# A change to a kernel

A Trainium2 kernel in raw Bass. Each change is traced through the code before it is run; then its result is given, and at the end why.

## The inputs

The reference program's inputs, by name, type and shape:

~~~text
x: float32 [32, 64, 1024]
itok_B_0_15: int32 [32]
itok_B_0_2: int32 [32]
itok_B_3_7: int32 [32]
L0_cond_weights: float32 [16, 64, 64]
L1_cond_weights: float32 [16, 64, 64]
L2_cond_W: float32 [1024, 1024]
L2_cond_lora_A: float32 [5, 1024, 32]
L2_cond_lora_B_w: float32 [1024, 32]
L3_cond_weight: float32 [8, 1024, 1024]
~~~

## The kernel

This version passes the check below. Parts that the changes do not touch are left out, as marked.

~~~python
import contextlib
import functools
import itertools
import numpy as np
import concourse.bass as bass
from concourse import mybir
F32 = mybir.dt.float32
F32R = mybir.dt.float32r
I32 = mybir.dt.int32
ALU = mybir.AluOpType
ACT = mybir.ActivationFunctionType
AX = mybir.AxisListType
P = 128
B, T, D = 32, 64, 1024
NC_, NL, R, NA = 16, 5, 32, 8
KT = D // P
PAIRS = B // 2
CH = 4
CT = B * T // CH
CB = B // CH
CP = PAIRS // CH
OPERANDS = 6
SLOTS = B // 2 + NA // 2
SURE = B // 2
ENDS = SURE - 1
LOOK = 2
RAW = 4
SEL = 4
RING = 12
UNIT = 2 * D
HALF = KT // 2
# ... lines 32 to 47 left out
def constants():
# ... lines 49 to 57 left out
    eye = np.concatenate([np.eye(P), np.concatenate([np.eye(T)] * 2)], axis=1).astype(np.float32)
    return consts, eye
def build(nc, xt, indices, w0t, w1, wt, lora_a, lora_b, w3t, plan_c, eye_c, out):
# ... lines 61 to 72 left out
    raw = sb("raw", [P, RAW, D], F32)
    stage_at = at[0]
    stage = sb("stage", [P, 2, D], F32)
    st_at = at[0]
    st = sb("st", [P, 2, 2, P], F32R)
    eye = sb("eye", [P, P + T], F32)
# ... lines 79 to 84 left out
    last_row = raw[:, 0, :]
    asked = sb("asked", [B, B], I32)
    mix_tab = stage[:, 0, :]
    w1_s, w0_s = stage[:, 1, 0:D // 2], stage[:, 1, D // 2:D]
    by_parity = lambda ap: ap.rearrange("p g (c e n) -> p g c e n", e=2, n=T)
    mix_tab_of = lambda rows, e: by_parity(mix_tab[rows, :].rearrange("p (g n) -> p g n", g=2))[:, :, :, e, :]
    b_split = sb("b_split", [P, D], F32R, offset=stage_at + 4 * D)
    low = sb("low", [P, CT], F32, offset=st_at)
# ... lines 93 to 97 left out
    b_diff = sb("b_diff", [P, CT], F32R, offset=b_at)
    low_split = sb("low_split", [P, 2, CT], F32R, offset=b_at + 4 * CT)
    assert b_at + 4 * 3 * CT <= ring_at
    tiles_of = lambda half: slice(HALF, KT) if half == 1 else slice(0, HALF)
    cols_of = lambda half: slice(D // 2, D) if half == 1 else slice(0, D // 2)
    chunk = lambda c: slice(CT * c, CT * (c + 1))
    four = lambda ap: ap.rearrange("p (k n) -> p k n", k=HALF)
    ring_f = sb("ring_f", [P, RING * UNIT], F32, offset=ring_at)
    def out_block(half, c):
        return xT[:, tiles_of(half), chunk(c)]
    w_slot = lambda w: (1, 0, 2, 1, 2, 1)[w]
    x_slot = lambda n: (3, 4, 5, 3, 4, 5, 3, 4, 5, 4, 3, 4, 5, 3)[n]
    hi_of = lambda q: four(ring[:, 2 * UNIT * q:2 * UNIT * q + UNIT])
    lo_of = lambda q: four(ring[:, 2 * UNIT * q + UNIT:2 * UNIT * (q + 1)])
    raw_of = lambda q: four(ring_f[:, 2 * UNIT * q + UNIT:2 * UNIT * (q + 1)])
    both_of = lambda q: ring[:, 2 * UNIT * q:2 * UNIT * (q + 1)].rearrange("p (t k n) -> p t k n", t=2, k=HALF)
    kw = four(raw[:, 0:2, :].rearrange("p a n -> p (a n)"))
    stg = four(raw[:, 2:4, :].rearrange("p a n -> p (a n)"))
    b_raw = raw[:, 0, :]
    b_less = raw[:, 1, 0:CT]
    leaf_b_raw = raw[:, 1, CT:CT + 2 * P]
# ... lines 119 to 126 stand in the diff
    first_unit = [as_leaf_w(ring[:, D // 2 * n:D // 2 * (n + 1)]) for n in range(4)]
    a22_r = four(ring[:, UNIT:2 * UNIT])
    quarter_r = lambda o, i: a22_r[:, 2 * (i - 1):2 * i, 2 * P * (o - 1):2 * P * o]
    LEAF_RAW = {"A11": (1, 1), "A12": (1, 2), "A21": (2, 1), "A22": (2, 2),
                "S1": (2, 2), "S2": (2, 2), "S3": (2, 1), "S4": (1, 2)}
    leaf_w_raw = lambda name: quarter(*LEAF_RAW[name])
    sel_part = lambda n: leaf_sel[:, n, :, :]
    leaf_w = {"A11": (sel_part(0), quarter_r(1, 1)), "S1": (sel_part(1), sel_part(2)), "A12": (sel_part(3), sel_part(4)),
              "S2": (sel_part(5), quarter_r(2, 2)), "S3": (first_unit[2], quarter_r(2, 1)),
              "S4": (first_unit[3], quarter_r(1, 2)), "A22": (first_unit[0], first_unit[1])}
    block4 = lambda i, j: t4_of(j - 1)[:, 2 * (i - 1):2 * i, :]
    leaf_x_raw = {"B11": block4(1, 1), "T1": block4(1, 1), "T3": block4(1, 2), "B21": block4(2, 1), "T4": block4(2, 1),
                  "B22": block4(2, 2), "T2": block4(2, 2)}
    LEAF_UNITS = {"B11": 10, "T1": 11, "B21": 6, "T3": 7, "T2": 8, "B22": 9, "T4": 2}
    x_parts = lambda u: [ring[:, UNIT * u + D * n:UNIT * u + D * (n + 1)].rearrange("p (k n) -> p k n", k=2) for n in range(2)]
    leaf_x = {name: x_parts(u) for name, u in LEAF_UNITS.items()}
    LEAF = (("L1", "A11", "B11"), ("L5", "S1", "T1"), ("L2", "A12", "B21"), ("L6", "S2", "T2"), ("L3", "S4", "B22"),
            ("L7", "S3", "T3"), ("L4", "A22", "T4"))
    nth = lambda order, name: order.index(name) + 1
# ... lines 146 to 152 stand in the diff
    ps_low = ps[2]
    l2_banks = [ps[i][:, j, :] for i in (0, 1, 3) for j in range(2)]
    NB = len(l2_banks)
    LEAF_AT = 4 * HALF
    def ps_l2(phase, j, o):
        return l2_banks[(HALF * (2 * phase + j) + o) % NB]
    ps_x, ps_y, ps_z = ([l2_banks[(LEAF_AT + 2 * n + o) % NB] for o in range(2)] for n in range(3))
    def bank_free(n):
        for name, first, count in (("c11", 0, KT), ("u3", KT, KT), ("R11", LEAF_AT, 2), ("R21", LEAF_AT + 2, 2),
                                   ("R12", LEAF_AT + 4, 2), ("c12", LEAF_AT + NB, KT)):
            if first <= n - NB < first + count:
                return s(name), n - NB - first + 1
    def nth_bank(phase, j, o):
        return HALF * (2 * phase + j) + o + (NB if phase == 2 else 0)
# ... lines 167 to 169 left out
    END_COLS = (slice(0, 512), slice(512, 768), slice(768, D))
    def end_acc(p, part):
        return (acc(p)[:, 0, :], acc(p)[:, 1, 0:256], acc(1 - p)[:, 1, 256:512])[part]
    TAIL = (slice(768, 896), slice(896, D))
    def tail_ps(p, half):
        return (acc(p)[:, 1, 0:128], acc(1 - p)[:, 1, 0:128])[half]
# ... lines 176 to 188 left out
    at_event = {e: n + 1 for n, e in enumerate(events)}
    x_last = [("low", 0, 3), ("low", 1, 3), ("C11", 0, 3), ("C11", 1, 3), ("P6", 0, 3), ("P7", 0, 3), ("P6", 1, 3), ("P7", 1, 3),
              ("C22", 0, 1), ("low", 2, 3), ("C12", 0, 3), ("C22", 1, 1), ("low", 3, 3), ("C12", 1, 3)]
    x_before = lambda n: {8: ("L5", 0, 1), 9: ("L3", 0, 1), 10: ("L7", 0, 1), 11: x_last[9], 12: x_last[8],
# ... lines 193 to 199 stand in the diff
        if name not in sem:
            sem[name] = nc.alloc_semaphore(name)
        return sem[name]
    def wait_l2(eng, event):
        eng.wait_ge(s("l2"), at_event[event])
    def x3_split(slot, k, start, n):
        at_slot = 2 * P * (slot % 2) + start
        return aT[:, 0, k, at_slot:at_slot + n]
    def r_tile(h):
        return aT[:, 1, 2 * h:2 * h + 2, :].rearrange("p k n -> p (k n)")
    tab = aT[:, 1, HALF:KT, :].rearrange("p k (c n) -> p (k c) n", n=P)
# ... lines 211 to 217 stand in the diff
        return ps_low[:, :, :].rearrange("p a (j t n) -> p (a j) t n", t=2, n=P)[:, :, part, :]
    def of_batch(ap, h):
        return ap.rearrange("p (j h n) -> p j h n", h=2, n=T)[:, :, h, :]
# ... lines 221 to 226 left out
    def ring_place(eng, word, field):
        return nc.s_assert_within(eng.snap(get(word, field) * (HALF * UNIT)), 0, (RING - HALF) * UNIT)
    def head(eng, i, lo, hi):
        return eng.value_load(plan[0:1, i:i + 1], min_val=lo, max_val=hi)
# ... lines 231 to 233 left out
    def end_slot(eng, n_slots):
        more = eng.snap(n_slots & (SURE - 1))
        m = within(eng, more + ENDS, ENDS, SLOTS - 1)
        half = within(eng, ((more + 1) >> 1) + ENDS // 2, ENDS // 2, (SLOTS - 1) // 2)
        return m, half, *(eng.value_load(plan[0:1, bass.ds(m + (HEAD - back), 1)], min_val=0, max_val=2 ** WORD - 1)
                          for back in range(2))
    def within(eng, value, lo, hi):
        return nc.s_assert_within(eng.snap(value), lo, hi)
    def out_part(row, part, rows=slice(0, T)):
        return out[bass.ds(row, 1), rows, END_COLS[part]].rearrange("a t d -> (a t) d")
# ... lines 244 to 250 stand in the diff
                if n >= 3:
                    wait_l2(sp, x_before(n))
                sp.dma_start(raw_of(x_slot(n)), x_block(half, c)).then_inc(s(f"x_in{n}"), 16)
            def load_w(w, out_half, in_half):
                if w >= 3:
                    wait_l2(sp, w_last[w_before(w)])
                sp.dma_start(raw_of(w_slot(w)), w_block(out_half, in_half)).then_inc(s(f"w_in{w}"), 16)
            def load_stg(half, c):
                sp.dma_start(stg, x_block(half, c)).then_inc(s("stg"), 16)
            def load_kw(src):
                sp.dma_start(kw, src).then_inc(s("kw"), 16)
            def load_keep(c):
                sp.dma_start(keep, x_block(2, c)).then_inc(s("keep"), 16)
            for k in range(HALF):
                one = slice(k, k + 1)
                sp.dma_start(raw_of(w_slot(0))[:, one, :], w_block(1, 1)[:, one, :]).then_inc(s(f"w_in0_{k}"), 16)
                if k:
                    sp.dma_start(raw_of(x_slot(0))[:, one, :], x_block(1, 0)[:, one, :]).then_inc(s(f"x_in0_{k}"), 16)
# ... lines 269 to 272 left out
            sp.dma_start(a_raw, lora_a).then_inc(s("stg"), 16)
            load_x(2, 2, 0)
            sp.dma_start(b_raw, lora_b).then_inc(s("kw"), 16)
            load_w(1, 1, 2)
            sp.dma_start(w1t, w_block(2, 1)).then_inc(s("w1t"), 16)
            sp.dma_start(w2t, w_block(1, 1)).then_inc(s("w2t"), 16)
            def load_later(half, c):
                sp.dma_start(later, x_block(half, c)).then_inc(s("later"), 16)
            sp.wait_ge(s("b_split"), 4)
            sp.wait_ge(s("leaf_b"), 3)
            load_kw(w_block(2, 2))
            load_x(3, 2, 1)
            load_keep(2)
# ... lines 286 to 322 stand in the diff
                    sp.wait_ge(s("w_lo"), n * KT + (t + WBASE - RAW + 1))
                    src = w3t[bass.ds(e, 1), t * P:(t + 1) * P, :].rearrange("a p (q n) -> p (a q) n", q=2)
                    sp.dma_start(adapter_raw(t), src).then_inc(s(f"raw{t % RAW}"), 16)
            def first_adapters(k, t0):
                e = head(sp, ADAPTER + k, 0, NA - 1)
                for t in range(t0, t0 + HALF):
                    if k == 0 and t < RAW:
                        sp.wait_ge(s("x_lo"), HALF * (12 if t < 2 else 14))
                    else:
                        sp.wait_ge(s("w_lo"), KT * k + t + WBASE - RAW + 1)
                    src = w3t[bass.ds(e, 1), t * P:(t + 1) * P, :].rearrange("a p (q n) -> p (a q) n", q=2)
                    sp.dma_start(adapter_raw(t), src).then_inc(s(f"raw{t % RAW}"), 16)
# ... lines 335 to 400 left out
        def _(pool):
            pool.wait_ge(s("eye"), 16)
            as_f32 = lambda ap: ap.bitcast(F32)
            def adapter_eyes(t0, n):
                for t in range(t0, t0 + HALF):
                    pool.wait_ge(*adapter_loaded(t, n))
                    q, col = divmod(P * t, D // 2)
                    dst = adapter_raw(t)[:, q, col:col + P]
                    pool.tensor_tensor(dst, dst, eye[:, 0:P], ALU.add).then_inc(s("a_eye"), 1)
            def slot_lo(i, word, tiles=(0, KT)):
# ... lines 411 to 413 left out
                for h in range(2):
                    pool.wait_ge(s("s_hi"), before_it + h + 1)
                    pool.tensor_tensor(x3_split(i, ks, P + h * T, T), xT[:, ks, bass.ds(which[h] * T, T)],
                                       as_f32(x3_split(i, ks, h * T, T)), ALU.subtract).then_inc(s("s_lo"), 1)
# ... lines 418 to 432 left out
            def mixers_last(word):
                cs = [pool.value_load(toks[0:1, 0, bass.ds(b, 1)], min_val=0, max_val=NC_ - 1) for b in batches(word)]
                def whole(rows, c, cols):
                    one = as_f32(tab[rows, bass.ds(c, 1), :]).rearrange("p c n -> p (c n)")
                    return pool.tensor_tensor(last_mix[rows, cols], one[:, 0:T], one[:, T:P], ALU.add)
# ... lines 438 to 443 left out
                with pool.Else():
                    whole(slice(0, P), cs[0], slice(0, T)).then_inc(s("end_st"), 3)
            def w_eyes(dst, name):
# ... lines 447 to 456 stand in the diff
            pool.wait_ge(s("plan"), 1)
            pool.memset(last_mix[:, :], 0.0).then_inc(s("zeroed"), 1)
            adapter_eyes(0, 0)
# ... lines 460 to 483 left out
                for i in range(ENDS, SLOTS - 1):
                    nested.enter_context(pool.If(n_slots > i + 1))
                    earlier, word = step(i, earlier, word)
# ... lines 487 to 493 stand in the diff
            act.dma_start(cells[:, 0:C_SIZE], plan_c).then_inc(s("consts"), 16)
            as_f32 = lambda ap: ap.bitcast(F32)
            def w_hi(w, src, ks=slice(0, HALF)):
                act.activation(hi_of(w_slot(w))[:, ks, :], src[:, ks, :], ACT.Copy).then_inc(s("w_hi"), ks.stop - ks.start)
            def x_hi(n, src, ks=slice(0, HALF)):
                act.activation(hi_of(x_slot(n))[:, ks, :], src[:, ks, :], ACT.Copy).then_inc(s("x_hi"), ks.stop - ks.start)
            halves = (slice(0, 2), slice(2, HALF))
            def w_loaded(w):
                act.wait_ge(s(f"w_in{w}"), 16)
                for ks in halves:
                    w_hi(w, raw_of(w_slot(w)), ks)
            def x_loaded(n):
                act.wait_ge(s(f"x_in{n}"), 16)
                for ks in halves:
                    x_hi(n, raw_of(x_slot(n)), ks)
            def x_from(n, src, name, value):
                act.wait_ge(s(name), value)
                if src is not None:
                    wait_l2(act, x_before(n))
                for ks in halves:
                    x_hi(n, raw_of(x_slot(n)) if src is None else src, ks)
            def select(pair, leaf=None):
                if leaf:
                    wait_l2(act, leaf)
                elif pair >= SEL:
                    wait_l2(act, ("low", (pair - SEL) // CP, (pair - SEL) % CP))
                for h in range(2):
                    b = 2 * pair + h
                    l = act.value_load(toks[0:1, 1, b:b + 1], min_val=0, max_val=NL - 1)
                    act.activation(a_sel[:, pair % SEL, :, h, :, :].rearrange("p k t r -> p k (t r)"),
                                   as_f32(a_tab[:, bass.ds(l, 1), :, :, :].rearrange("p l k t r -> p (l k) (t r)")),
                                   ACT.Copy).then_inc(s("a_sel"), 1)
# ... lines 526 to 531 left out
            def low_highs(c):
                j = c % 2
                act.wait_ge(s("low_sum"), c + 1)
                if c >= 2:
                    wait_l2(act, ("L4" if j == 0 else "L3", 0, 1))
# ... lines 537 to 539 left out
            def copy_out(event, phase, j, dst, name, os=range(HALF)):
                for o in os:
                    wait_l2(act, (event, j, o))
                    act.activation(dst[:, o, :], ps_l2(phase, j, o), ACT.Copy).then_inc(s(name), 1)
            t1 = lambda j, os=range(HALF): copy_out("P1", 0, j, out_block(2, j), "t1", os)
            c11 = lambda j, os=range(HALF): copy_out("C11", 0, j, out_block(1, j), "c11", os)
            u2 = lambda j, os=range(HALF): copy_out("P6", 1, j, out_block(1, j + 2), "u2", os)
            u3 = lambda j, os=range(HALF): copy_out("P7", 1, j, out_block(2, j + 2), "u3", os)
            def seed(j, os):
                for o in os:
                    act.wait_ge(s("t1"), HALF * j + o + 1)
                    act.wait_ge(*bank_free(nth_bank(1, j, o)))
                    act.activation(ps_l2(1, j, o), out_block(2, j)[:, o, :], ACT.Copy).then_inc(s("seed"), 1)
# ... lines 553 to 557 left out
            def leaf_x_hi(name, before, sum_of=None):
                wait_l2(act, before)
                if sum_of is None:
                    act.wait_ge(s("T4"), 2 if name == "B22" else 1)
                else:
                    act.wait_ge(s("leaf_x"), in_leaf_x(sum_of))
                act.activation(leaf_x[name][0], leaf_x_raw[name], ACT.Copy).then_inc(s("leaf_x_hi"), 1)
# ... lines 565 to 573 left out
            def w_from(w, src, name, value):
                act.wait_ge(s(name), value)
                if w >= 3 and src is not None:
                    wait_l2(act, w_last[w_before(w)])
                for ks in halves:
                    w_hi(w, raw_of(w_slot(w)) if src is None else src, ks)
            first_two, last_two = (0, 1), (2, 3)
            act.wait_ge(s("w_in0_0"), 16)
            act.activation(hi_of(w_slot(0))[:, 0, P:], raw_of(w_slot(0))[:, 0, P:], ACT.Copy).then_inc(s("w_hi_off"), 1)
            act.wait_ge(s("A11"), 1)
            act.activation(hi_of(w_slot(0))[:, 0, 0:P], raw_of(w_slot(0))[:, 0, 0:P], ACT.Copy).then_inc(s("w_hi"), 1)
            for k in range(1, HALF):
                one = slice(k, k + 1)
                act.wait_ge(s("A11"), k + 1)
                w_hi(0, raw_of(w_slot(0)), one)
                act.wait_ge(s(f"x_in0_{k}"), 16)
                act.wait_ge(s("x_hi"), k)
                x_hi(0, raw_of(x_slot(0)), one)
            x_loaded(1)
            act.wait_ge(s("stg"), in_stg("a"))
# ... lines 594 to 600 left out
            act.wait_ge(s("kw"), 16)
            act.activation(b_split[:, :], b_raw, ACT.Copy, scale=0.5).then_inc(s("b_split"), 1)
            w_loaded(1)
            t1(0)
# ... lines 605 to 612 left out
            t1(1, first_two)
            for pair in range(4, 7):
                select(pair)
            c11(0, first_two)
            select(7)
            x_loaded(3)
            c11(0, last_two)
# ... lines 620 to 681 stand in the diff
                act.activation(dst, adapter_raw(t), ACT.Copy).then_inc(s("w_hi"), 1)
            wait_l2(act, ("C22", 1, 1))
            for t in range(HALF):
                adapter_hi(t, in_two(unit(KT + t, 0)), 0)
# ... lines 686 to 712 left out
            for t in range(HALF, HALF + 2):
                adapter_hi(t, in_two(unit(t - HALF, 0)), 0)
            act.wait_ge(s("c12"), 2 * HALF)
            slot_hi(0, word, (HALF, KT))
            for t in range(HALF + 2, KT):
                adapter_hi(t, in_two(unit(t - HALF, 0)), 0)
            slot_hi(1, slot_word(act, 1))
            act.wait_ge(s("mix_twice"), 2)
# ... lines 721 to 752 left out
            def last(p):
# ... lines 754 to 756 left out
                act.wait_ge(s("w_lo"), end_adapter)
# ... lines 758 to 772 left out
            for i in range(ENDS):
                earlier, word = step(i, earlier, word)
                if i == LOOK:
                    end_mixed, half, end_word, ahead = end_slot(act, n_slots)
                    odd, end_row = act.snap(end_mixed & 1), batches(end_word)[0]
                    end_steps = within(act, end_mixed * KT + BEFORE3, KT * ENDS, KT * SLOTS + BEFORE3)
                    end_stored = within(act, half * 32, 32 * (ENDS // 2), 16 * SLOTS)
# ... lines 780 to 789 left out
        def _(dve):
            as_f32 = lambda ap: ap.bitcast(F32)
            dve.wait_ge(s("x_in0_0"), 16)
            dve.tensor_copy(hi_of(x_slot(0))[:, 0, :], raw_of(x_slot(0))[:, 0, :]).then_inc(s("x_hi"), 1)
            dve.wait_ge(s("eye"), 16)
            def plus_eye(n):
# ... lines 796 to 798 left out
                dve.tensor_tensor(v, v, eye[:, P:P + T].unsqueeze(1).to_broadcast([P, NC_ // 2, T]), ALU.add)\
                   .then_inc(s("w01i"), 1)
            def mix_twice():
                dve.wait_ge(s("mix_tab"), 2)
                for e in range(2):
                    own, other = slice(T * e, T * (e + 1)), slice(T * (1 - e), T * (2 - e))
                    dve.tensor_copy(mix_tab_of(other, e), mix_tab_of(own, e)).then_inc(s("mix_twice"), 1)
            def w_lo(w, src, ks=slice(0, HALF)):
                dve.wait_ge(s("w_hi"), HALF * w + ks.stop)
                q = w_slot(w)
                dve.tensor_tensor(lo_of(q)[:, ks, :], src[:, ks, :], as_f32(hi_of(q)[:, ks, :]), ALU.subtract)\
                   .then_inc(s("w_lo"), ks.stop - ks.start)
            def x_lo(n, src=None, ks=slice(0, HALF)):
                dve.wait_ge(s("x_hi"), HALF * n + ks.stop)
                q = x_slot(n)
                src = raw_of(q) if src is None else src
                dve.tensor_tensor(lo_of(q)[:, ks, :], src[:, ks, :], as_f32(hi_of(q)[:, ks, :]), ALU.subtract)\
                   .then_inc(s("x_lo"), ks.stop - ks.start)
            halves = (slice(0, 2), slice(2, HALF))
            def w_los(w, src):
                for ks in halves:
                    w_lo(w, src, ks)
            def x_los(n, src=None):
                for ks in halves:
# ... lines 823 to 837 stand in the diff
                else:
# ... lines 839 to 854 stand in the diff
                dve.wait_ge(s("leaf_w_hi"), in_w_hi(name))
                hi, lo = leaf_w[name]
                dve.tensor_tensor(lo, leaf_w_raw(name), as_f32(hi), ALU.subtract).then_inc(s("leaf_w"), 1)
            def leaf_w_first():
                leaf_w_lo("A22")
                dve.wait_ge(s("leaf_w"), in_leaf_w("lo A22"))
                leaf_w_sum("S1", quarter(2, 1), quarter(2, 2), ALU.add)
                leaf_w_lo("S1")
# ... lines 863 to 872 stand in the diff
            def leaf_x_sum(name, a, b, op, after):
                dve.wait_ge(s("leaf_x"), in_leaf_x(after))
                dve.tensor_tensor(leaf_x_raw[name], a, b, op).then_inc(s("leaf_x"), 1)
            def leaf_x_lo(name):
                dve.wait_ge(s("leaf_x_hi"), in_x_hi(name))
                hi, lo = leaf_x[name]
                dve.tensor_tensor(lo, leaf_x_raw[name], as_f32(hi), ALU.subtract).then_inc(s("leaf_x"), 1)
            def leaf_add(event, src, other, dst, name, after=None):
                for o in range(2):
                    if after is not None:
                        dve.wait_ge(s(after[0]), after[1] + o)
                    if event is not None:
                        wait_l2(dve, (event, 0, o))
                    dve.tensor_tensor(dst[:, o, :], src[o], other[:, o, :], ALU.add).then_inc(s(name), 1)
            def tiles2(ap):
                return [ap[:, o, :] for o in range(2)]
            def s2():
# ... lines 890 to 917 stand in the diff
                v = low[:, :].rearrange("p (j n) -> p j n", n=P)
                dve.wait_ge(s("low_cols"), c + 1)
                dve.tensor_tensor(v, low_parts_of(0), v, ALU.add).then_inc(s("low_sum"), 1)
            def low_lows(c):
                for h, src in ((0, 0), (1, 2)):
                    dve.wait_ge(s("low_hi"), 5 * c + h + 1)
                    rows = slice(R * src, R * (src + 1))
                    dve.tensor_tensor(of_batch(low_split[2 * R:3 * R, c % 2, :], h), of_batch(low[rows, :], h),
                                      as_f32(of_batch(low_split[rows, c % 2, :], h)), ALU.subtract).then_inc(s("low_lo"), 1)
# ... lines 927 to 929 left out
            def plan_steps():
                used, done = [C_SIZE], [0]
                def cell(*shape):
                    n = int(np.prod(shape))
# ... lines 934 to 958 left out
                def rows(ap, n):
                    return ap.unsqueeze(1).to_broadcast([B, n, ap.shape[1]])
# ... lines 961 to 970 left out
                cnt, half, occurs, key = cell(NA), cell(NA), cell(NA), cell(NA)
# ... lines 972 to 1014 left out
                nth, lo, hi = cell(1), cell(1), cell(1)
# ... lines 1016 to 1071 left out
            def take(n=None):
                for _ in itertools.islice(making, n):
                    pass
            making = plan_steps()
            def diagonal(k):
                dve.wait_ge(s(f"w_in0_{k}"), 16)
                d = raw_of(w_slot(0))[:, k, P * k:P * (k + 1)]
                dve.tensor_tensor(d, d, eye[:, 0:P], ALU.add).then_inc(s("A11"), 1)
            diagonal(0)
            loras = []
            for k in range(HALF):
                one = slice(k, k + 1)
                x_lo(0, None, one)
                if k < HALF - 1:
                    diagonal(k + 1)
                w_lo(0, raw_of(w_slot(0)), one)
# ... lines 1088 to 1094 left out
            x_los(1)
            dve.wait_ge(s("a_tab"), 1)
            dve.tensor_tensor(a_tab[:, :, :, 1, :].rearrange("p l k r -> p (l k) r"), a_raw.rearrange("p (a r) -> p a r", r=R),
                              as_f32(a_tab[:, :, :, 0, :].rearrange("p l k r -> p (l k) r")), ALU.subtract).then_inc(s("a_tab"), 1)
            x_los(2)
# ... lines 1100 to 1104 left out
            w_los(1, raw_of(w_slot(1)))
            dve.wait_ge(s("kw"), 16)
            dve.tensor_tensor(b_less, b_raw[:, cols_of(1)], b_raw[:, cols_of(2)], ALU.subtract).then_inc(s("b_less"), 1)
            dve.tensor_tensor(leaf_b_raw, b_raw[:, 0:2 * P], b_raw[:, 2 * P:4 * P], ALU.subtract).then_inc(s("leaf_b"), 1)
# ... lines 1109 to 1111 left out
            for n, (v, src) in enumerate(((b_split, b_raw), (b_diff, b_less))):
                if n:
                    dve.wait_ge(s("b_split"), 3)
                dve.scalar_tensor_tensor(v[3 * R:, :], src[3 * R:, :], 0.5, as_f32(v[3 * R:, :]),
                                         ALU.mult, ALU.subtract).then_inc(s("b_split"), 1)
            low_lows(0)
            dve.wait_ge(s("leaf_b"), 2)
# ... lines 1119 to 1181 stand in the diff
                for t in range(*tiles):
                    dve.wait_ge(s("w_hi"), n * KT + (WBASE + t + 1))
                    dve.tensor_tensor(in_two(unit_of(t, 1)), adapter_raw(t), as_f32(in_two(unit_of(t, 0))), ALU.subtract)\
                       .then_inc(s("w_lo"), 1)
# ... lines 1186 to 1189 left out
            dve.tensor_tensor(tab[:, :, T:P], mix_tab.rearrange("p (c n) -> p c n", n=T), as_f32(tab[:, :, 0:T]), ALU.subtract)\
               .then_inc(s("tab_lo"), 1)
            n_slots = head(dve, N_SLOTS, SURE, SLOTS)
            def rows_lo(p, r_hi):
                for h in range(2):
                    own, other = slice(h * T, (h + 1) * T), slice((1 - h) * T, (2 - h) * T)
                    dve.wait_ge(s("r_hi"), r_hi + h + 1)
                    dve.tensor_tensor(r_tile(h)[other, :], acc(p)[own, :, :].rearrange("p a n -> p (a n)"),
                                      as_f32(r_tile(h)[own, :]), ALU.subtract).then_inc(s("r_lo"), 1)
            def mixed_sum(p, word, cols, name):
                single = get(word, SINGLE)
                with dve.If(single < 1):
                    for h in range(2):
# ... lines 1203 to 1205 left out
                        dve.tensor_tensor(dst, mixed_ps[h][own, :, :].rearrange("p a n -> p (a n)"), dst, ALU.add)\
                           .then_inc(s(name), 1)
                with dve.Else():
                    for n in range(2):
                        dve.wait_ge(s("cols"), cols + n + 1)
                        dst = stage[0:T, p, 512 * n:512 * (n + 1)]
                        dve.tensor_tensor(dst, mixed_ps[0][0:T, n, :], dst, ALU.add).then_inc(s(name), 1)
            def adapter_part(word, flag, place, tiles):
                with dve.If(get(word, flag) > 0):
                    n = dve.snap(get(word, THIS))
                    off = ring_place(dve, word, place)
                    adapter_lo(tiles, n, lambda t, part: ring[:, bass.ds(off + t % HALF * UNIT + part * D, D)])
# ... lines 1218 to 1238 left out
            for i in range(ENDS):
                earlier, word = step(i, earlier, word)
                if i == LOOK:
                    m, half, _, ahead = end_slot(dve, n_slots)
# ... lines 1243 to 1253 left out
        def _(pe):
# ... lines 1255 to 1263 left out
            def leaf(nth, dst, start, ready=None, extra=()):
                name, w, x = LEAF[nth]
                (w_hi, w_lo), (x_hi, x_lo) = leaf_w[w], leaf_x[x]
                pe.wait_ge(s("leaf_w"), in_leaf_w("lo " + w))
                pe.wait_ge(s("leaf_x"), in_leaf_x("lo " + x))
# ... lines 1269 to 1281 left out
            def main(w, n, dst, o, start, stop, ks=range(HALF)):
                whole_wait = o == 0
                qw, qx = w_slot(w), x_slot(n)
                for k in ks:
                    if whole_wait:
                        pe.wait_ge(s("w_lo"), HALF * w + (k // 2 + 1) * 2)
                        pe.wait_ge(s("x_lo"), HALF * n + (k // 2 + 1) * 2)
# ... lines 1289 to 1294 left out
            def product(w, n, phase, j, start, stop, ready, os=range(HALF)):
                for o in os:
# ... lines 1297 to 1300 left out
                    main(w, n, ps_l2(phase, j, o), o, start, stop).then_inc(s("l2"), 1)
            def low_rank(c, upper, lower):
# ... lines 1303 to 1306 left out
                pe.wait_ge(s("x_lo"), HALF * (max(upper, lower) + 1))
                for j in range(CP):
                    pair = CP * c + j
                    pe.wait_ge(s("a_sel" if c else "a_sel0"), 2 * (pair + 1 - (CP if c else 0)))
# ... lines 1311 to 1325 left out
            def delta1(j, phase, o):
                return delta(b_split, D // 2 + P * o, j, ps_l2(phase, j, o)).then_inc(s("l2"), 1)
            def delta2(j, phase, o, stop=True):
                return delta(b_split, P * o, j, ps_l2(phase, j, o), stop).then_inc(s("l2"), 1)
            w, x = (hi_of(w_slot(0)), lo_of(w_slot(0))), (hi_of(x_slot(0)), lo_of(x_slot(0)))
            for k in range(HALF):
                for a, b in ((0, 0), (0, 1), (1, 0)):
# ... lines 1333 to 1339 left out
                    elif b:
                        pe.wait_ge(s("x_lo"), k + 1)
                    else:
                        pe.wait_ge(s("w_lo"), k + 1)
# ... lines 1344 to 1358 left out
            for j in range(2):
                low_rank(j, j, 2 + j)
                for o in range(HALF):
                    pe.wait_ge(s("t1"), HALF * j + o + 1)
# ... lines 1363 to 1380 left out
            for j in range(2):
# ... lines 1382 to 1394 left out
                for o in range(HALF):
# ... lines 1396 to 1399 left out
                    delta(b_diff, P * o, j, ps_l2(2, j, o)).then_inc(s("l2"), 1)
# ... lines 1401 to 1405 left out
            def products(i, mine, passes, tiles):
                count8, offs, _ = mine
                for k in range(*tiles):
                    if i == 0 and k == HALF:
                        pe.wait_ge(s("s_lo"), 4)
                    pe.wait_ge(s("w_lo"), count8 + (k + 1 + WBASE - KT))
# ... lines 1412 to 1476 left out
            def slot_tail(i, earlier, mine):
                if i:
                    if i > 1:
                        pe.wait_ge(s("staged"), 2 * (i - 1))
                    else:
                        pe.wait_ge(s("low_sum"), CH)
                    mix((i - 1) % 2, earlier, 4 * i, 2 * i)
                slot_part(i, mine, True)
            def end_products(p, passes, part, tiles=(0, KT)):
                count8, offs, _ = end_record
                cols = END_COLS[part]
                for k in range(*tiles):
                    if part == 0:
                        pe.wait_ge(s("w_lo"), count8 + (k + 1 + WBASE - KT))
# ... lines 1491 to 1497 left out
            def last_slot(p):
# ... lines 1499 to 1519 left out
                for half in range(2):
                    pe.wait_ge(s("end_rows"), 3)
                    pe.matmul(tail_ps(p, half), last_mix[:, :], last_row[:, TAIL[half]], start=True, stop=True)\
# ... lines 1523 to 1548 left out
_OUT = (B, T, D)
def kernel(x, itok_B_0_15, itok_B_0_2, itok_B_3_7, L0_cond_weights, L1_cond_weights, L2_cond_W,
# ... lines 1551 to 1553 left out
    lay = np.ascontiguousarray
    consts, eye = constants()
    w0 = np.asarray(L0_cond_weights).transpose(2, 0, 1)
    w1 = np.asarray(L1_cond_weights).transpose(1, 0, 2)
# ... lines 1558 to 1568 stand in the diff
        "plan_c": consts, "eye_c": eye,
    }
    nc = bacc.Bacc("TRN2", target_bir_lowering=False, num_devices=1, dynamic_dma_scratch_size=1024)
# ... lines 1572 to 1575 left out
~~~

## The check

Each version is built for the chip and then run in the instruction-level simulator with its race detector on. The run must end, and the outputs must be finite and agree with the reference within bounds. A version can fail by a data race, a semaphore race, a deadlock, NaN or inf, wrong values, a read of memory that it has not written, or a refusal by the build. The simulator fills memory that was never written with NaN and refuses most reads of bytes that still belong to an earlier tile.

## Change 1, to the kernel above

~~~diff
--- before.py
+++ after.py
@@ -119,8 +119,13 @@
     a_raw = raw[:, 2:4, :].rearrange("p a n -> p (a n)")[:, 0:NL * KT * R]
     w1t, w2t, keep, b11 = out_block(2, 2), out_block(2, 3), out_block(1, 3), out_block(1, 2)
     later = w2t
+    kw_flat, stg_flat = (raw[:, n:n + 2, :].rearrange("p a n -> p (a n)") for n in (0, 2))
+    s1_flat = ring_f[:, (2 * w_slot(4) + 1) * UNIT:(2 * w_slot(4) + 2) * UNIT]
+    flat_block = lambda src, a, half: src[a:a + 1, 2 - half:3 - half].rearrange("a b p k n -> p (a b k n)")
+    diagonal_of = lambda ap: ap.rearrange("p (k m n) -> p (k m) n", k=HALF, n=P)[:, 0:HALF * HALF:HALF + 1, :]
+    eye4 = eye[:, 0:P].unsqueeze(1).to_broadcast([P, HALF, P])
     t4_of = lambda j: out_block(2, j)
-    x8_raw = raw_of(1)
+    x10_raw = raw_of(1)
     a22 = raw_of(0)
     quarter = lambda o, i: a22[:, 2 * (i - 1):2 * i, 2 * P * (o - 1):2 * P * o]
     as_leaf_w = lambda ap: ap.rearrange("p (k n) -> p k n", k=2)
@@ -146,7 +151,7 @@
     in_w_hi = functools.partial(nth, ("A22", "A12", "A11", "S1", "S3", "S2", "S4"))
     in_x_hi = functools.partial(nth, ("B11", "T1", "B21", "T3", "B22", "T2", "T4"))
     in_leaf_w = functools.partial(nth, ("lo A22", "S1", "lo S1", "S3", "S2", "lo A12", "S4", "lo A11", "lo S3", "lo S2", "lo S4"))
-    in_leaf_x = functools.partial(nth, ("lo B11", "T1", "lo T1", "T3", "lo B21", "lo T3", "lo B22", "T2", "lo T2", "T4", "lo T4"))
+    in_leaf_x = functools.partial(nth, ("lo B11", "T1", "T3", "lo T1", "lo B21", "lo T3", "lo B22", "T2", "T4", "lo T2", "lo T4"))
     def unit(g, part):
         return ring[:, g * UNIT + part * D:g * UNIT + (part + 1) * D]
     ps = [nc.alloc_psum_tensor(f"ps{i}", [P, 2, 512], F32) for i in range(4)]
@@ -193,7 +198,7 @@
                           13: x_last[10]}.get(n) or x_last[n - 3]
     w_last = [("P1", 1, 3), ("C11", 1, 3), ("P6", 1, 3), ("P7", 1, 3), ("C22", 1, 1), ("C12", 1, 3)]
     w_before = lambda w: max(v for v in range(w) if w_slot(v) == w_slot(w))
-    IN_STG = ("a", "B12_0", "B12_1", "B11_0 again", "B22_0", "B11_1 again", "B22_1")
+    IN_STG = ("a", "B12_0", "B11_1", "B11_0", "B11_1 again")
     in_stg = lambda name: 16 * (IN_STG.index(name) + 1)
     sem = {}
     def s(name):
@@ -211,7 +216,7 @@
     def in_two(ap):
         return ap.rearrange("p (q n) -> p q n", q=2)
     def adapter_raw(t):
-        return in_two(raw[:, t % RAW, :])
+        return in_two(raw[:, (t + 2) % RAW, :])
     def adapter_loaded(t, n):
         return s(f"raw{t % RAW}"), n * 32 + 16 * (t // RAW + 1)
     def low_parts_of(part):
@@ -244,7 +249,7 @@
     with nc.Block() as block:
         @block.sync
         def _(sp):
-            block_of = lambda src, a, half: src[a:a + 1, 2 - half:3 - half].rearrange("a b k p n -> p (a b k) n")
+            block_of = lambda src, a, half: src[a:a + 1, 2 - half:3 - half].rearrange("a b p k n -> p (a b k) n")
             x_block = lambda half, c: block_of(xt, c, half)
             w_block = lambda out_half, in_half: block_of(wt, 2 - out_half, in_half)
             def load_x(n, half, c):
@@ -286,37 +291,30 @@
             sp.wait_ge(s("a_tab"), 2)
             load_stg(1, 2)
             sp.dma_start(b11, x_block(1, 0)).then_inc(s("b11"), 16)
+            sp.wait_ge(s("seed"), HALF)
+            sp.dma_start(t4_of(0), x_block(2, 0)).then_inc(s("B21_0"), 16)
             wait_l2(sp, ("C11", 1, 3))
             sp.dma_start(a22, w_block(2, 2)).then_inc(s("a22"), 16)
-            sp.wait_ge(s("seed"), HALF)
-            sp.dma_start(t4_of(0), x_block(2, 0)).then_inc(s("B21_0"), 16)
             sp.wait_ge(s("x_lo"), HALF * 6)
             load_keep(3)
             sp.wait_ge(s("w_lo"), HALF * 4)
-            load_later(1, 1)
+            load_later(1, 3)
             sp.wait_ge(s("T4"), 1)
-            load_stg(1, 3)
-            sp.wait_ge(s("T2"), 2)
+            load_stg(1, 1)
+            sp.wait_ge(s("T3"), 2)
             load_later(2, 1)
+            sp.wait_ge(s("T4"), 2)
             sp.wait_ge(s("x_lo"), HALF * 7)
-            sp.wait_ge(s("T4"), 2)
             load_stg(1, 0)
             load_w(4, 1, 1)
             wait_l2(sp, w_last[3])
-            sp.dma_start(x8_raw, x_block(1, 2)).then_inc(s("x_in8"), 16)
+            sp.dma_start(x10_raw, x_block(2, 2)).then_inc(s("x_in10"), 16)
+            sp.wait_ge(s("x_lo"), HALF * 9)
+            load_stg(1, 1)
             load_x(9, 1, 2)
-            sp.wait_ge(s("T1"), 1)
-            load_stg(2, 2)
-            sp.wait_ge(s("x_lo"), HALF * 9)
-            wait_l2(sp, ("L4", 0, 1))
-            load_w(5, 1, 2)
-            sp.wait_ge(s("S4"), 1)
-            load_kw(x_block(1, 3))
-            sp.wait_ge(s("x_lo"), HALF * 11)
-            load_stg(1, 1)
+            sp.wait_ge(s("w_lo"), HALF * 6)
+            load_kw(x_block(2, 3))
             load_x(12, 1, 3)
-            sp.wait_ge(s("T1"), 2)
-            load_stg(2, 3)
             def load_adapter(n, t0):
                 e = sp.value_load(plan[0:1, bass.ds(n + ADAPTER, 1)], min_val=0, max_val=NA - 1)
                 for t in range(t0, t0 + HALF):
@@ -447,10 +445,24 @@
                 for k in range(HALF):
                     v = dst[:, k, P * k:P * (k + 1)]
                     pool.tensor_tensor(v, v, eye[:, 0:P], ALU.add).then_inc(s(name), 1)
+            for n in range(2):
+                pool.wait_ge(s("S2"), 2 + n)
+                v = diagonal_of(kw_flat)
+                pool.tensor_tensor(v, v, eye4, ALU.subtract).then_inc(s("S2"), 1)
             pool.wait_ge(s("S3"), 1)
             w_eyes(w2t, "S3")
             pool.wait_ge(s("a22"), 16)
             w_eyes(a22, "A22")
+            pool.wait_ge(s("stg"), in_stg("B11_0"))
+            pool.dma_start(stg_flat, flat_block(xt, 2, 1), accum_op=ALU.add).then_inc(s("T1"), 16)
+            pool.wait_ge(s("w_in4"), 16)
+            pool.dma_start(s1_flat, kw_flat, accum_op=ALU.add).then_inc(s("S1_sum"), 16)
+            pool.wait_ge(s("S1_sum"), 16)
+            pool.dma_start(kw_flat, flat_block(wt, 0, 2), accum_op=ALU.add).then_inc(s("S4"), 16)
+            v = diagonal_of(s1_flat)
+            pool.tensor_tensor(v, v, eye4, ALU.add).then_inc(s("S1"), 1)
+            pool.wait_ge(s("stg"), in_stg("B11_1 again"))
+            pool.dma_start(stg_flat, flat_block(xt, 3, 1), accum_op=ALU.add).then_inc(s("T1"), 16)
             pool.wait_ge(s("low_lo"), 2 * CH)
             pool.wait_ge(s("low_hi"), 5 * CH)
             pool.memset(st[:, :, :, :].bitcast(F32), 0.0).then_inc(s("zeroed"), 1)
@@ -487,7 +499,7 @@
             mixers_last(end_word)
         @block.scalar
         def _(act):
-            act.dma_start(raw_of(x_slot(0))[:, 0, :], xt[0, 1, 0]).then_inc(s("x_in0_0"), 16)
+            act.dma_start(raw_of(x_slot(0))[:, 0, :], xt[0, 1, :, 0, :]).then_inc(s("x_in0_0"), 16)
             act.dma_start(eye[:, :], eye_c).then_inc(s("eye"), 16)
             act.dma_start(toks[:, :, :], indices).then_inc(s("toks"), 16)
             act.dma_start(asked[:, :], indices[:, 2, :].to_broadcast([B, B])).then_inc(s("consts"), 16)
@@ -620,62 +632,61 @@
             seed(0, first_two)
             t1(1, last_two)
             low_out(1)
-            w_from(2, kw, "S2", 2)
+            w_from(2, kw, "S2", 4)
             x_from(4, stg, "T2", 1)
             c11(1, first_two)
             seed(0, last_two)
             x_from(5, keep, "T3", 1)
             c11(1, last_two)
             w_from(3, w2t, "S3", HALF + 1)
+            u2(0, first_two)
             act.wait_ge(s("A22"), HALF)
             wait_l2(act, ("low", 1, 3))
             for name in ("A22", "A12", "A11"):
                 leaf_w_hi(name)
-            u2(0, first_two)
+            u2(0, (2,))
             leaf_w_sum_hi("S1")
+            u2(0, (3,))
             leaf_w_sum_hi("S3")
             leaf_w_sum_hi("S2")
-            u2(0, last_two)
+            u3(0, (0,))
+            seed(1, first_two)
+            u3(0, (1,))
             x_from(6, stg, "T2", 2)
             leaf_w_sum_hi("S4")
-            u3(0, first_two)
-            seed(1, first_two)
-            x_from(7, keep, "T3", 2)
             u3(0, (2,))
             seed(1, last_two)
+            x_from(7, keep, "T3", 2)
             u3(0, (3,))
             leaf_x_hi("B11", x_last[5])
             act.wait_ge(s("x_lo"), HALF * 8)
-            u2(1, (0,))
+            u2(1, first_two)
             leaf_x_hi("T1", x_last[5], "T1")
-            u2(1, (1, 2, 3))
+            u2(1, last_two)
             leaf_x_hi("B21", x_last[6])
             leaf_x_hi("T3", x_last[6], "T3")
             act.wait_ge(s("T4"), 2)
-            u3(1, first_two)
-            w_from(4, None, "S1", 2)
-            u3(1, last_two)
+            u3(1)
             leaf_x_hi("B22", x_last[7])
             leaf_seed()
             leaf_x_hi("T2", x_last[7], "T2")
-            act.wait_ge(s("leaf_x"), in_leaf_x("T4"))
+            act.wait_ge(s("leaf_x"), in_leaf_x("lo T2"))
             leaf_out("L5", ps_z, out_block(2, 1)[:, 2:4, :], "R22")
+            w_from(4, None, "S1", 1)
             leaf_x_hi("T4", w_last[3], "T4")
-            x_from(8, x8_raw, "T1", 1)
+            x_from(8, stg, "T1", 16)
             leaf_out("L6", ps_y, out_block(2, 1)[:, 0:2, :], "U2")
-            for pair in range(8, 10):
+            for pair in range(8, 12):
                 select(pair, ("L6", 0, 1))
-            x_from(10, stg, "stg", in_stg("B22_0"))
-            for pair in range(10, 12):
-                select(pair, ("L6", 0, 1))
+            x_from(10, x10_raw, "x_in10", 16)
             x_loaded(9)
-            w_from(5, None, "S4", 1)
+            w_from(5, kw, "S4", 16)
             low_out(2)
             for pair in range(12, 16):
                 select(pair)
-            x_from(11, kw, "T1", 2)
+            x_from(11, stg, "T1", 32)
             x_loaded(12)
-            x_from(13, stg, "stg", in_stg("B22_1"))
+            x_from(13, kw, "kw", 48)
             low_out(3)
             def adapter_hi(t, dst, count8):
                 act.wait_ge(s("a_eye"), count8 + (t + 1))
@@ -823,15 +834,18 @@
                     x_lo(n, src, ks)
             def t3(j):
                 dve.wait_ge(s("keep"), 16 * (j + 1))
-                dve.wait_ge(s("stg"), in_stg(f"B12_{j}"))
-                dve.tensor_tensor(keep, keep, stg, ALU.subtract).then_inc(s("T3"), 1)
+                if j == 0:
+                    dve.wait_ge(s("stg"), in_stg("B12_0"))
+                else:
+                    dve.wait_ge(s("later"), 16)
+                dve.tensor_tensor(keep, keep, later if j else stg, ALU.add).then_inc(s("T3"), 1)
             def t2(j):
                 dve.wait_ge(s("T3"), j + 1)
                 if j == 0:
                     dve.wait_ge(s("b11"), 16)
                 else:
-                    dve.wait_ge(s("later"), 16)
-                dve.tensor_tensor(stg, later if j else b11, keep, ALU.add).then_inc(s("T2"), 1)
+                    dve.wait_ge(s("stg"), in_stg("B11_1"))
+                dve.tensor_tensor(stg, stg if j else b11, keep, ALU.add).then_inc(s("T2"), 1)
             def t4(j):
                 if j == 0:
                     dve.wait_ge(s("B21_0"), 16)
@@ -839,16 +853,7 @@
                     dve.wait_ge(s("later"), 32)
                     dve.wait_ge(s("seed"), 2 * HALF)
                 dve.wait_ge(s("T2"), j + 1)
-                dve.tensor_tensor(t4_of(j), later if j else t4_of(0), stg, ALU.subtract).then_inc(s("T4"), 1)
-            def t1(j):
-                dve.wait_ge(s("stg"), in_stg(f"B11_{j} again"))
-                if j == 0:
-                    dve.wait_ge(s("x_in8"), 16)
-                    v = x8_raw
-                else:
-                    dve.wait_ge(s("kw"), 48)
-                    v = kw
-                dve.tensor_tensor(v, v, stg, ALU.subtract).then_inc(s("T1"), 1)
+                dve.tensor_tensor(t4_of(j), later if j else t4_of(0), stg, ALU.add).then_inc(s("T4"), 1)
             def leaf_w_sum(name, a, b, op):
                 dve.tensor_tensor(leaf_w_raw(name), a, b, op).then_inc(s("leaf_w"), 1)
             def leaf_w_lo(name):
@@ -863,10 +868,11 @@
                 leaf_w_sum("S3", quarter(1, 1), quarter(2, 1), ALU.subtract)
                 dve.wait_ge(s("leaf_w"), in_leaf_w("lo S1"))
                 leaf_w_sum("S2", quarter(2, 2), quarter(1, 1), ALU.subtract)
-            def leaf_w_rest():
+            def leaf_w_fourth():
                 leaf_w_lo("A12")
                 dve.wait_ge(s("leaf_w"), in_leaf_w("lo A12"))
                 leaf_w_sum("S4", quarter(1, 2), quarter(2, 2), ALU.subtract)
+            def leaf_w_rest():
                 for name in ("A11", "S3", "S2", "S4"):
                     dve.wait_ge(s("leaf_w"), in_leaf_w("S4"))
                     leaf_w_lo(name)
@@ -890,28 +896,16 @@
                 dve.wait_ge(s("w1t"), 16)
                 dve.wait_ge(s("w2t"), 16)
                 dve.wait_ge(s("kw"), 32)
-                dve.tensor_tensor(kw, kw, w1t, ALU.add).then_inc(s("S2"), 1)
+                dve.tensor_tensor(kw, w1t, kw, ALU.subtract).then_inc(s("S2"), 1)
                 dve.wait_ge(s("S2"), 1)
                 dve.tensor_tensor(kw, kw, w2t, ALU.subtract).then_inc(s("S2"), 1)
             def s3():
                 dve.wait_ge(s("S2"), 2)
                 dve.tensor_tensor(w2t, w2t, w1t, ALU.subtract).then_inc(s("S3"), 1)
-            def s1():
-                dve.wait_ge(s("w_in4"), 16)
-                v = raw_of(w_slot(4))
-                dve.tensor_tensor(v, v, kw, ALU.add).then_inc(s("S1"), 1)
-                dve.wait_ge(s("S1"), 1)
-                at_diag = (2 * w_slot(4) + 1) * UNIT
-                v = ring_f[:, at_diag:at_diag + HALF * (D // 2 + P)].rearrange("p (k n) -> p k n", k=HALF)[:, :, 0:P]
-                dve.tensor_tensor(v, v, eye[:, 0:P].unsqueeze(1).to_broadcast([P, HALF, P]), ALU.add).then_inc(s("S1"), 1)
-            def s4():
-                dve.wait_ge(s("w_in5"), 16)
-                v = raw_of(w_slot(5))
-                dve.tensor_tensor(v, v, kw, ALU.subtract).then_inc(s("S4"), 1)
             def add_out(event, phase, j, src, dst, name, os=range(HALF)):
                 for o in os:
                     wait_l2(dve, (event, j, o))
-                    dve.tensor_tensor(dst[:, o, :], ps_l2(phase, j, o), src[:, o, :], ALU.add).then_inc(s(name), 1)
+                    dve.tensor_tensor(dst[:, o, :], ps_l2(phase, j, o), src[:, o, :], ALU.subtract).then_inc(s(name), 1)
             c22 = lambda j: add_out("C22", 2, j, out_block(2, j + 2), out_block(2, j + 2), "c22")
             c12 = lambda j: add_out("C12", 2, j, out_block(1, j + 2), out_block(1, j + 2), "c12")
             def low_sum(c):
@@ -1119,63 +1113,62 @@
             dve.scalar_tensor_tensor(leaf_b[3 * R:, :], leaf_b_raw[3 * R:, :], 0.5, as_f32(leaf_b[3 * R:, :]),
                                      ALU.mult, ALU.subtract).then_inc(s("leaf_b"), 1)
             dve.wait_ge(s("consts"), 32)
-            take(2)
+            take(4)
             s2()
             x_los(3)
             s3()
             t3(0)
             t2(0)
             low_parts(1)
+            take(2)
             w_los(2, kw)
             x_los(4, stg)
             x_los(5, keep)
             w_los(3, w2t)
-            take(4)
-            mix_twice()
             t4(0)
             leaf_w_first()
             t3(1)
             t2(1)
+            leaf_w_fourth()
             x_los(6, stg)
             leaf_w_rest()
             x_los(7, keep)
-            take(6)
             t4(1)
             leaf_x_lo("B11")
             leaf_x_sum("T1", block4(1, 2), block4(1, 1), ALU.subtract, "lo B11")
+            leaf_x_sum("T3", block4(2, 2), block4(1, 2), ALU.subtract, "T1")
             leaf_x_lo("T1")
-            leaf_x_sum("T3", block4(2, 2), block4(1, 2), ALU.subtract, "T1")
-            take()
+            mix_twice()
+            take(2)
             leaf_x_lo("B21")
             leaf_x_lo("T3")
-            s1()
-            w_los(4, raw_of(w_slot(4)))
+            take(3)
             leaf_x_lo("B22")
             leaf_x_sum("T2", block4(2, 2), block4(1, 1), ALU.subtract, "lo B22")
+            leaf_x_sum("T4", block4(2, 1), block4(2, 2), ALU.subtract, "T2")
             leaf_x_lo("T2")
-            leaf_x_sum("T4", block4(2, 1), block4(2, 2), ALU.subtract, "T2")
+            w_los(4, raw_of(w_slot(4)))
             leaf_x_lo("T4")
-            t1(0)
+            x_los(8, stg)
             v11, v21, v12, v22 = (out_block(2, 2 + j)[:, 2 * q:2 * q + 2, :] for j in range(2) for q in range(2))
             r11, r21, r12, r22 = (out_block(2, j)[:, 2 * q:2 * q + 2, :] for j in range(2) for q in range(2))
-            x_los(8, x8_raw)
             leaf_add("L2", ps_x, v11, r11, "R11", ("u3", 1))
             leaf_add(None, tiles2(r22), v22, r22, "V22", ("R22", 1))
             leaf_add(None, tiles2(r12), v12, r12, "V12", ("U2", 1))
-            leaf_add("L3", ps_z, r12, r12, "R12", ("V12", 1))
+            take(2)
             leaf_add("L7", ps_y, r22, r22, "U3", ("V22", 1))
-            x_los(10, stg)
+            x_los(10, x10_raw)
             leaf_add("L4", ps_y, v21, r21, "R21")
             x_los(9)
-            s4()
+            leaf_add("L3", ps_z, r12, r12, "R12", ("V12", 1))
+            take()
+            w_los(5, kw)
             low_parts(2)
-            w_los(5, raw_of(w_slot(5)))
             c22(0)
-            t1(1)
-            x_los(11, kw)
+            x_los(11, stg)
             x_los(12)
             c12(0)
-            x_los(13, stg)
+            x_los(13, kw)
             low_parts(3)
             c22(1)
             def adapter_lo(tiles, n, unit_of):
@@ -1558,11 +1551,11 @@
     la = np.asarray(L2_cond_lora_A).reshape(NL, KT, P, R).transpose(0, 2, 1, 3)
     lb = np.asarray(L2_cond_lora_B_w).transpose(1, 0)
     arrays = {
-        "xt": lay(np.asarray(x).reshape(CH, CT, 2, HALF, P).transpose(0, 2, 3, 4, 1)),
+        "xt": lay(np.asarray(x).reshape(CH, CT, 2, HALF, P).transpose(0, 2, 4, 3, 1)),
         "indices": lay(np.stack([np.asarray(i) for i in (itok_B_0_15, itok_B_0_2, itok_B_3_7)]).reshape(1, 3, B)),
         "w0t": lay(w0.reshape(T, 2, D // 2).transpose(1, 0, 2).reshape(P, D // 2)),
         "w1": lay(w1.reshape(T, 2, D // 2).transpose(1, 0, 2).reshape(P, D // 2)),
-        "wt": lay(np.asarray(L2_cond_W).reshape(2, D // 2, 2, HALF, P).transpose(0, 2, 3, 4, 1)),
+        "wt": lay(np.asarray(L2_cond_W).reshape(2, D // 2, 2, HALF, P).transpose(0, 2, 4, 3, 1)),
         "lora_a": lay(la.reshape(NL, P, KT * R).transpose(1, 0, 2).reshape(P, NL * KT * R)),
         "lora_b": lay(np.concatenate([lb] * (P // R), axis=0)),
         "w3t": lay(np.asarray(L3_cond_weight).transpose(0, 2, 1)),
~~~

### Trace

1. The diff, hunk by hunk.
- Views: `kw_flat`, `stg_flat`, `s1_flat`, `flat_block`, `diagonal_of`, `eye4`; `x8_raw` becomes `x10_raw`, still `raw_of(1)`.
- `in_leaf_x` is reordered. `IN_STG` shrinks to five loads. `adapter_raw` shifts by two rows of `raw`.
- `block_of` and both host arrays take p before k.
- SP: new load order, and `load_w(5, 1, 2)` with its wait for L4 goes away.
- Pool: -2I on `kw`, accumulating DMAs into `stg`, S1 and `kw`, and the S1 diagonal.
- ACT: x_0 load, `u2`/`u3`/`seed` order, sources of x8, x10, x11, x13, w4, w5.
- DVE: signs of T3, T2, T4, S2, `add_out`; `t1`, `s1`, `s4` removed; plan, leaf and L3 order.

2. Layout. The host transposes become (0,2,4,3,1), giving [a, b, p, k, n]. `block_of` reads "a b p k n" and ACT reads `xt[0, 1, :, 0, :]`. Both match.

3. Do the signs still give the product? S2 = A21-A22-A11, S3 = A11-A21, T3 = B22+B12, T2 = B11+T3, T4 = B21+T2. This is Winograd with A12, A22, B12 and B21 negated. Then C21 = U3 + A22*T4. S1 = S2+A11 and T1 = B11+B12 give C22 = S1*T1 - U3. C12 = S1*T1 + (S2+A12)*B22 - U2. `add_out` subtracts its source, so the scheme is right provided S4 is S2+A12.

4. Identity parts. S2 must carry -2I, and the Pool loop subtracts `eye4` at S2 counts 2 and 3, ending at 4. ACT waits for 4. `diagonal_of` takes rows 0,5,10,15 of 16, which are the diagonal tiles. S1 adds one I. This closes.

5. Which block does S4 add? `w_block` is `block_of(wt, 2 - out_half, in_half)`, so A12 = `w_block(1, 2)` has a = 1. The new line is `flat_block(wt, 0, 2)`, with a = 0 and second index 0, which is `w_block(2, 2)` = A22. `kw` becomes A21-A11-2I and not S2+A12. C12 then lacks its A12*B22 term: finite and wrong, on every schedule.

6. `stg` counts: a 16, B12_0 32, B11_1 48, B11_0 64, B11_1 again 80. SP issues (1,2), (1,1), (1,0), (1,1) in that order. The first (1,1) waits T4>=1, after `x_los(4, stg)`. (1,0) waits T4>=2 and x_lo>=28. The last waits x_lo>=36, after x8 was read. Counts and readers agree.

7. Pool DMAs. Accumulation is a GpSimd feature, as the Trainium skill's DMA page says, so each is on the right queue. That page also warns that an accumulate must wait for other accesses of its bytes. T1 waits for the B11 load. S1 waits w_in4; `kw` at S2 = 4 is ordered through x_lo>=28, since x6 follows `w_los(2, kw)`. S4 waits S1_sum>=16, after the read of `kw`. These are ordered.

8. Leaf order on DVE: lo B11, T1, T3, lo T1, lo B21, lo T3, lo B22, T2, T4, lo T2, lo T4. It equals the list. R22 overwrites block4(2,2), read by T4 and lo T2; ACT waits for lo T2 = 10, which covers both. The weight list also matches with `leaf_w_fourth` split off.

9. Adapter rows: t = 0,1 use raw 2,3 after x_lo>=48. DVE runs 8, 10, 9, 11, and x11 takes the count to 48. t = 2,3 use raw 0,1 after 56, after x13. This closes. `last_row` writers are left out.

10. `later`: load (1,3) waits w_lo>=16; t3(1) waits 16; load (2,1) waits T3>=2; t4(1) waits 32. `u3(1)` writes that block after T4>=2. Ordered.

11. Circular waits? seed(1) tiles 0,1 need c11 7,8; tiles 2,3 need u3 1,2, already issued. x_lo(10) waits x_hi>=42, met by the first half of x9, whose load waits L3 and x_lo>=36 only. No cycle is visible.

12. Who guards the destination of w5? `w_slot(5)` = 1, and `hi_of(1)` = ring units [2, 3), that is unit 2. `LEAF_UNITS["T4"]` = 2, so T4's hi and lo occupy all of unit 2, and PE reads them in L4, the last leaf. Before the change, SP ran `wait_l2(sp, ("L4", 0, 1))`, then `load_w(5, 1, 2)`; DVE waited w_in5, and ACT waited S4, a chain after L4.

13. The new ACT line is `w_from(5, kw, "S4", 16)`. It waits S4>=16, from a Pool DMA gated by w_in4 and S1_sum, and `w_last[w_before(5)]` = `w_last[3]` = ("P7",1,3), before the leaves. Earlier on ACT: select waits L6, x10 waits L7, x8 waits L5. `x_loaded(9)` waits a load gated by L3. None reaches L4.

14. Could DVE supply the order? `leaf_add("L4", ...)` comes after `x_los(10, x10_raw)`, but ACT waits nothing that DVE signals after it before w5. `low_highs(2)` does wait for L4, but `low_out(2)` stands after `w_from(5, ...)`. So ACT's write of unit 2 and PE's read of T4 in L4 have no order. The Trainium skill's overview says engines run independently and meet only through semaphores.

15. lo_of(1) for w5 overlaps `x10_raw`. DVE writes it after its own `x_los(10)`, which waited for ACT's reads, and the waits inside `take()` between the two cover DVE's own read. This closes.

16. Two faults remain. The wrong A block is certain in values but shows only when outputs are compared. The unordered write of ring unit 2 against L4 is a missing edge on every schedule, and the detector meets it during the run. Whether it flags an edge whose accesses happen not to overlap in time is the open point. The forecast is a data race first, with wrong values behind it.

Verdict before the run: it fails with a data race (chance of passing: 3 in 100).

### Result

The version failed with a data race.

~~~text
RaceCondition: Single-core race (core 0)
WRITE(ring_51) without proper synchronization with prior op READ(ring_51) which is PE instruction #573, but this WRITE is only synchronized with PE instructions through #560.
Prior Instruction I-16255 :  PE Matmult out=[dt.float32@ps0_set+512:[[1024, 128], [1, 512]]] in=[dt.float32r@ring_51_set+4608:[[24576, 128], [1, 512]], dt.float32r@ring_51_set+896:[[24576, 128], [1, 128]]] start_tensor_calc=False stop_tensor_calc=False tile_size=(128, 128) tile_position=(0, 0) 
Current Instruction I-7249 : ACT Activation out=[dt.float32r@ring_51_set+4096:[[24576, 128], [1, 1024]]] in=[dt.float32@raw_52_set:[[4096, 128], [1, 1024]], 0, 1, 0] func=ActivationFunctionType.Copy  update:S[w_hi]+=2
~~~

## Trying a fix

Steps 12 to 14 found it: the ACT write at `ring_51` 4096 is w5's `hi_of(1)`, unit 2, and PE's read at 4608 is a part of T4 in L4. `w_from(5, kw, "S4", 16)` needs the L4 wait. Step 5's slip, `flat_block(wt, 0, 2)`, needs a = 1 for A12.

~~~diff
--- before.py
+++ after.py
@@ -459,5 +459,5 @@
             pool.dma_start(s1_flat, kw_flat, accum_op=ALU.add).then_inc(s("S1_sum"), 16)
             pool.wait_ge(s("S1_sum"), 16)
-            pool.dma_start(kw_flat, flat_block(wt, 0, 2), accum_op=ALU.add).then_inc(s("S4"), 16)
+            pool.dma_start(kw_flat, flat_block(wt, 1, 2), accum_op=ALU.add).then_inc(s("S4"), 16)
             v = diagonal_of(s1_flat)
             pool.tensor_tensor(v, v, eye4, ALU.add).then_inc(s("S1"), 1)
@@ -681,4 +681,5 @@
             x_from(10, x10_raw, "x_in10", 16)
             x_loaded(9)
+            wait_l2(act, ("L4", 0, 1))
             w_from(5, kw, "S4", 16)
             low_out(2)
~~~

The wait orders both halves of w5's high part after the last leaf. It should add no cycle: ACT issues T4's high part earlier, DVE takes L7 before `x_los(10, x10_raw)`, and `low_out(2)` waits for L4 soon afterwards anyway. The index makes S4 equal S2+A12. The remaining risk is a hidden race in left-out lines, such as those that write `last_row` after the shift of `adapter_raw`, or a value error. A pass is more likely than not. Chance of passing: 82 in 100.

The patched version passed the check.

The pass confirms the two hunks together; neither was tested alone, and the patched version was not run on a chip. The wait cures the race with a real edge and keeps the rest of the change. T4 fills all of unit 2, so no part of that write may run before L4 has read it. That `low_out(2)` waits for L4 is a guess at its left-out body, likely through `low_highs(2)`. The wait could also stand inside `w_from` for w = 5.

## Why change 1 failed

Before the change, `wait_l2(sp, ("L4", 0, 1))` stood before `load_w(5, 1, 2)`. DVE waited for that load and ACT for S4, so the load's wait also protected the high part of w5. The rule is that of the Trainium skill's overview: engines order only through semaphores. The second fault's rule is in the code: `w_block` takes a = 2 - `out_half`, so A12 has a = 1.

A chip would have the same missing edge, and L4 could read w5 data as T4 if ACT ran early. Not run.

The trace in hindsight. The forecast was right. Steps 12 to 14 decided it: nothing before ACT's write reaches L4. On recount step 1 is false in two items of its list: `t2` keeps `ALU.add` and changes its source and its wait for j = 1, so T2's sign did not change, and w4 is still read from `raw_of(w_slot(4))`, with its S1 count going from 2 to 1 and its call moved after `leaf_out("L5", ...)`. Neither bears on the verdict. Step 14 placed the L4 wait of `low_highs(2)` after w5 by way of `low_out(2)`, whose body is left out.

The detector reported the missing edge of step 16 before any comparison of outputs. The message does not show whether the two accesses overlapped in time, so that question stays open. Step 5's second fault is mended in the patched version, which has `flat_block(wt, 1, 2)`. Its wrong values alone were not run.

To carry over. When a load is replaced by one into another buffer, list every wait that stood before the old load. Check whether a later write to the old slot, here ACT's high part of w5 over T4's unit, relied on it.
